# A change to a kernel

A Trainium2 kernel in raw Bass. Each change is traced through the code before it is run; then its result is given, and at the end why.

## The inputs

From the reference program:

~~~python
kernel_name = 'mk_perceiver_d2_seqx_r4_f7acd6'
~~~

The reference program's inputs, by name, type and shape:

~~~text
x: float32 [2, 256, 256]
ctx_1024: float32 [2, 4096, 256]
L0_xattn_Wq: float32 [256, 256]
L0_xattn_bq: float32 [256]
L0_xattn_Wk: float32 [256, 256]
L0_xattn_bk: float32 [256]
L0_attn_Wq: float32 [256, 256]
L0_attn_bq: float32 [256]
L0_attn_Wk: float32 [256, 256]
L0_attn_bk: float32 [256]
L0_attn_Wv: float32 [256, 256]
L0_attn_bv: float32 [256]
L0_attn_Wo: float32 [256, 256]
L0_attn_bo: float32 [256]
L0_attn_beta: float32 [1]
L0_ffn_cn_w1: float32 [256, 256]
L0_ffn_cn_b1: float32 [256]
L0_ffn_cn_w2: float32 [256, 128]
L0_ffn_cn_b2: float32 [128]
L0_ffn_cn_w3: float32 [128, 64]
L0_ffn_cn_b3: float32 [64]
L0_ffn_cn_w4: float32 [64, 1]
L0_ffn_cn_b4: float32 [1]
L0_ffn_gc_w1: float32 [256, 128]
L0_ffn_gc_b1: float32 [128]
L0_ffn_gc_w2: float32 [128, 64]
L0_ffn_gc_b2: float32 [64]
L0_ffn_gc_w3: float32 [64, 1]
L0_ffn_gc_b3: float32 [1]
L0_ffn_adaptive_range: float32 [1]
L1_xattn_Wq: float32 [256, 256]
L1_xattn_bq: float32 [256]
L1_xattn_Wk: float32 [256, 256]
L1_xattn_bk: float32 [256]
L1_xattn_Wv: float32 [256, 256]
L1_xattn_bv: float32 [256]
L1_attn_Q: float32 [16, 64, 256]
L1_attn_K: float32 [16, 64, 256]
L1_attn_VO: float32 [16, 256, 256]
L1_ffn_in_proj_w: float32 [768, 256]
L1_ffn_in_proj_b: float32 [768]
L1_ffn_out_proj_w: float32 [256, 256]
L1_ffn_out_proj_b: float32 [256]
L1_ffn_ln1_g: float32 [256]
L1_ffn_ln1_b: float32 [256]
L1_ffn_ln2_g: float32 [256]
L1_ffn_ln2_b: float32 [256]
L1_ffn_wg: float32 [256, 8]
L1_ffn_w1: float32 [8, 256, 1024]
L1_ffn_b1: float32 [8, 1024]
L1_ffn_w2: float32 [8, 1024, 256]
L1_ffn_b2: float32 [8, 256]
~~~

## The kernel

This version passes the check below. Parts that the changes do not touch are left out, as marked.

~~~python
from contextlib import ExitStack
from itertools import chain
import math
import numpy as np
import concourse.bass as bass
from concourse import mybir
ALU = mybir.AluOpType
ACT = mybir.ActivationFunctionType
AX = mybir.AxisListType
F32 = mybir.dt.float32
F16 = mybir.dt.float16
U32 = mybir.dt.uint32
P = 128
B, SEQ, D = 2, 256, 256
N = B * SEQ
NT = N // P
DC = D // P
# ... lines 18 to 32 left out
H2, D2 = 64, 4
# ... lines 34 to 40 left out
COL = {n: i for i, n in enumerate(COLS)}
# ... lines 42 to 59 left out
PE, ACTE, DVE = range(3)
# ... lines 61 to 101 left out
def side_steps(engine, L, half, steps):
    for which in range(2):
        for _ in range(SIDE_AT[L][which][engine].count(half)):
# ... lines 105 to 116 left out
def build(nc, x, ctx, consts, cols, w_x, w_a, w_ao, b_a, w_f1, w_f2, w_f3, w_f4, w_g1, w_g2, w_g3, w_y, w_yv, b_yv,
          w_l, w_vo, w_in, w_out, rows6, w_gate, w_e1, b_e1, w_e2, b_e2, consts6, out):
    with ExitStack() as stack:
# ... lines 120 to 122 left out
        def s(name):
            if name not in sems:
                sems[name] = stack.enter_context(nc.semaphore(name))
            return sems[name]
        ps = stack.enter_context(nc.psum_tensor("ps", [P, 8, 512], F32))
# ... lines 128 to 134 left out
        X = sb("X", [P, NT, D])
# ... lines 136 to 139 left out
        ident, tri, tris = const[:, 0, :], const[:, 1, :], const[:, 2, :]
# ... lines 141 to 154 left out
        S = arena[:, 0:SRING * CH].rearrange("p (n k) -> p n k", n=SRING)
# ... lines 156 to 159 left out
        xnT = work[:, 2560:3072].rearrange("p (c n) -> p c n", c=DC)
# ... lines 161 to 166 left out
        F2 = work[:, 0:2048].rearrange("p (t f) -> p t f", t=2)
        qk2 = [work[:, 3072:3584], work[:, 2048:2560]]
        v2 = work[:, 3584:4096].rearrange("p (t d) -> p t d", t=2)
        t2 = work[:, 2560:3072]
        s2 = sb("s2", [P, P])
# ... lines 172 to 175 left out
        xnT_of = lambda what, b: in_chunks(fX[b]) if what in "fy" else xnT
        qT_of = lambda what, b: in_chunks(fA[b]) if what == "y" else qT
        h1, h2, h3 = [in_chunks(a) for a in fA], fB, [a[0:64, 0:SEQ] for a in fA]
        th, cpl, tw = fB, fB, h1
# ... lines 180 to 187 left out
        wf1 = cut(2816, (DC, D))
# ... lines 189 to 233 left out
        id16 = s2[:, 0:64].bitcast(F16)
# ... lines 235 to 249 left out
        def queries_times_keys(engine, j):
            q = qkv[:, j:NT:2, 0:256].unsqueeze(2).broadcast_to([P, 2, 2, D])
            k = qkv[:, j:NT:2, 256:512].unsqueeze(1).broadcast_to([P, 2, 2, D])
            return engine.tensor_tensor(prods[j].rearrange("p (l m d) -> p l m d", l=2, m=2), q, k, ALU.mult)
        block = stack.enter_context(nc.Block())
        @block.sync
        def _(sp):
            sp.dma_start(X[:, 0:2, :], x_tiles[:, 0:2]).then_inc(s("x_in0"), 16)
# ... lines 258 to 266 left out
            for g in range(NG):
# ... lines 268 to 273 left out
                if g == 1:
                    sp.dma_start(X[:, 2:4, :], x_tiles[:, 2:4]).then_inc(s("x_in1"), 16)
# ... lines 276 to 279 left out
                if g == 6:
                    for dst, src in ((wf1, w_f1), (wf2, w_f2), (wf3, w_f3), (wg1, w_g1),
# ... lines 282 to 336 left out
            for b in range(B):
                sp.wait_ge(s("x_final"), b + 1)
                sp.dma_start(out_tiles[:, 2 * b:2 * b + 2], X[:, 2 * b:2 * b + 2, :]).then_inc(s("stored"), 16)
            sp.wait_ge(s("stored"), 16 * B)
        @block.tensor
        def _(pe):
            def keep_busy(n, to):
                o = ones[:, :].bitcast(F16)
                for _ in range(n):
                    pe.matmul(ps[:, to, 0:SEQ], o[:, 0:P], o, start=True, stop=True, skip_group_check=True)
# ... lines 347 to 353 left out
                        mm = pe.transpose(ps[:, side_banks(what, b)[0], (c * 2 + t) * P:(c * 2 + t + 1) * P],
                                          xn_of(what, b)[:, t, c * P:(c + 1) * P], ident)
                mm.then_inc(s("xn_turned"), 1)
            def project(what, b):
                k = (what == "y") * B + b
                b0, b1, b2 = side_banks(what)
                xnT, qT = xnT_of(what, b), qT_of(what, b)
                yield
                yield
                turn_norm(what, b)
                yield
                pe.wait_ge(s("xnT"), NORM[what, b] + 1)
                pe.wait_ge(s("wx_in"), 16 if what == "x" else 32)
                for e in range(DC):
                    for c in range(DC):
                        mm = pe.matmul(ps[:, b1, e * SEQ:(e + 1) * SEQ], wx[:, 0, c, e * P:(e + 1) * P], xnT[:, c, :],
                                       start=(c == 0), stop=(c == DC - 1))
                mm.then_inc(s("px_q"), 1)
                yield
                pe.wait_ge(s("qT"), k + 1)
                bk = COL[what + "_bk0"]
                for t in range(2):
                    for e in range(DC):
                        pe.matmul(ps[:, b0, t:t + 1], qT[:, e, t * P:(t + 1) * P], col[:, bk + e:bk + e + 1],
                                  start=(e == 0), stop=(e == DC - 1))
                for c in range(DC):
                    for e in range(DC):
                        mm = pe.matmul(ps[:, b2, c * SEQ:(c + 1) * SEQ], wx[:, 1, e, c * P:(c + 1) * P], qT[:, e, :],
                                       start=(e == 0), stop=(e == DC - 1))
                mm.then_inc(s("px_qt"), 1)
                yield
            def linear_attention(b):
                b0, b1, b2 = side_banks("a", b)
                yield
                yield
                turn_norm("a", b)
                yield
                pe.wait_ge(s("xnT"), NORM["a", b] + 1)
                pe.wait_ge(s("wa_in"), 48)
                lhs = lambda t, c: xnT[:, c, t * P:(t + 1) * P]
                for t in range(2):
                    for c in range(DC):
                        pe.matmul(ps[:, b1, t * D:(t + 1) * D], lhs(t, c), wa[:, c, 512:768], start=(c == 0), stop=(c == DC - 1))
                for t in range(2):
                    for c in range(DC):
                        mm = pe.matmul(ps[:, b0 if t == 0 else b2, :], lhs(t, c), wa[:, c, 0:512],
                                       start=(c == 0), stop=(c == DC - 1))
                    mm.then_inc(s("a_qkv"), 1)
                    yield
                for _ in range(LA_WAIT):
# ... lines 404 to 421 stand in the diff
                mm.then_inc(s("a_oT_ps"), 1)
                yield
                pe.wait_ge(s("a_oT"), b + 1)
                for t in range(2):
                    for c in range(DC):
                        mm = pe.matmul(ps[:, b1, t * D:(t + 1) * D], t2[:, (c * 2 + t) * P:(c * 2 + t + 1) * P], wao[:, c, :],
                                       start=(c == 0), stop=(c == DC - 1))
                mm.then_inc(s("a_out"), 1)
                yield
            def feed_forward(b):
                xnT = xnT_of("f", b)
                yield
                yield
                turn_norm("f", b)
                yield
                pe.wait_ge(s("xnT"), NORM["f", b] + 1)
                pe.wait_ge(s("wf_in"), 112)
                for i in range(CYCLES):
                    n = b * CYCLES + i
                    if i:
# ... lines 442 to 458 stand in the diff
                        pe.wait_ge(s("f_gs"), 3 * b + 1)
                        pe.matmul(ps[0:64, 7, 1:2], wg2, g1s, start=True, stop=True).then_inc(s("f_g"), 1)
                    yield
                    pe.wait_ge(s("f_h2"), n + 1)
                    pe.matmul(ps[0:64, 3, SEQ:2 * SEQ], wf3, h2[b], start=True, stop=True).then_inc(s("f_3"), 1)
                    if i == 0:
                        pe.wait_ge(s("f_gs"), 3 * b + 2)
                        pe.wait_ge(s("wrep"), 2)
                        pe.matmul(ps[:, 7, 2:3], wg3, g2s[0:64, :], start=True, stop=True).then_inc(s("f_g"), 1)
                    yield
                    pe.wait_ge(s("f_h3"), n + 1)
                    if i == 0:
                        pe.wait_ge(s("f_gs"), 3 * b + 3)
                    pe.matmul(ps[:, 7, SEQ:2 * SEQ], wf4, h3[b], start=True, stop=True).then_inc(s("f_4"), 1)
                    yield
                    yield
                pe.wait_ge(s("f_x"), (b + 1) * CYCLES)
                for t in range(2):
                    for c in range(DC):
                        mm = pe.transpose(ps[:, 2, (t * 2 + c) * P:(t * 2 + c + 1) * P], xnT[:, c, t * P:(t + 1) * P], ident)
                mm.then_inc(s("f_back"), 1)
                yield
            def prep(g):
                pe.wait_ge(s("ctx_hi"), g + 1)
                pe.wait_ge(s("ctx_lo"), g + 1)
                if g >= 1:
                    pe.wait_ge(s("ctT_hi"), g)
                    pe.wait_ge(s("ctT_lo"), g)
                for h in range(2):
                    to = ps[:, 2 + h, :].bitcast(F16).rearrange("p (t c k) -> p t c k", t=KT, c=DC)
                    for t in range(KT):
                        for c in range(DC):
                            mm = pe.transpose(to[:, t, c, :], CN[:, g * KT + t, h, c * P:(c + 1) * P],
                                              ident16[:, :])
                mm.then_inc(s("ctT_ps"), 1)
            def scores(L, u, c, midway):
                n, b = L * NJ + u * NCH + c, u // 2
                if c == 0 and u % 2 == 0:
                    pe.wait_ge(s("qt_lo"), B * L + b + 1)
                    pe.wait_ge(s("qt_hi"), B * L + b + 1)
                if L == 0:
                    g = b * NCH + c
                    if g < PE_TURNS:
                        pe.wait_ge(s("ctT_hi"), g + 1)
                        pe.wait_ge(s("ctT_lo"), g + 1)
                    elif u % 2 == 0:
                        pe.wait_ge(s("ctT_in%d" % (g % 2)), 16 * ((g - PE_TURNS) // 2 + 1))
                if n >= 2:
                    pe.wait_ge(s("score_copied"), n - 1)
                if c == 1 and u % 2 == 0 and L * NU + u:
# ... lines 509 to 583 left out
            def low_rank_attention():
                for b in range(B):
                    pe.wait_ge(s("xnT"), NORM["l", b] + 1)
                    for j in range(H5 // 2):
# ... lines 588 to 591 left out
                        for i in range(2):
                            for c in range(DC):
                                for k, (wh, xh) in enumerate(((0, 0), (0, 1), (1, 0))):
                                    mm = pe.matmul(ps[:, n % 4, i * SEQ:(i + 1) * SEQ], wl[:, j, wh, (2 * c + i) * P:(2 * c + i + 1) * P],
                                                   xT5[:, xh, c, b * SEQ:(b + 1) * SEQ], start=(c == 0 and k == 0),
# ... lines 597 to 600 left out
                def scores5(i):
# ... lines 602 to 604 left out
                    for p in range(2):
                        j, t = in_step(i, p)
                        for n, (qh, kh) in enumerate(((0, 0), (0, 1), (1, 0))):
                            for e in range(2):
                                r = slice(64 * e, 64 * e + 64)
                                mm = pe.matmul(ps[:, e, p * SEQ:(p + 1) * SEQ],
                                               QK5[r, qh, j, 0, b * SEQ + t * P:b * SEQ + (t + 1) * P],
                                               QK5[r, kh, j, 1, b * SEQ:(b + 1) * SEQ], start=(n == 0), stop=(n == 2))
# ... lines 613 to 623 left out
                def mix5(i):
# ... lines 625 to 628 left out
                    for d in range(DC):
                        n = 0
                        for u in range(2):
                            pu = slice(u * SEQ, (u + 1) * SEQ)
                            for xh, pt in ((0, pth), (1, pth), (0, ptl)):
                                mm = pe.matmul(ps[:, 4 + i % 2, d * SEQ:(d + 1) * SEQ], xl5[b][:, xh, u, d * P:(d + 1) * P],
# ... lines 635 to 740 left out
            def experts():
# ... lines 742 to 762 left out
                for g in range(E6 // 2):
                    to = ps[:, 2 + g, 0:SEQ].bitcast(F16)
# ... lines 765 to 791 left out
                def down(g):
# ... lines 793 to 797 left out
                    for half in range(2):
                        pe.wait_ge(s("m_hT"), 2 * g + 1 + half)
                        for f in range(half * FC // 2, (half + 1) * FC // 2):
# ... lines 801 to 828 left out
            for _ in range(4):
                next(first)
            prep(0)
            for _ in first:
                pass
            side0, attention1 = chain(linear_attention(0), feed_forward(0), project("y", 0)), linear_attention(1)
            attend(0, (project("x", 1), side0))
            between(PE, side0, attention1)
            side1, entry = chain(feed_forward(1), project("y", 1)), enter_low_rank()
            attend(1, (side1, entry))
            for _ in entry:
                pass
            low_rank_attention()
            last_attention()
            experts()
        @block.scalar
        def _(act):
            def project(what, b):
                k = (what == "y") * B + b
                yield
                yield
                yield
                yield
                act.wait_ge(s("px_qt"), k + 1)
                if k >= 2:
                    act.wait_ge(s("score"), (b + 1) * 2 * NCH)
                act.activation(qtl[:, 0, :, b * SEQ:(b + 1) * SEQ], bank(7, a=DC), ACT.Copy).then_inc(s("qt_hi"), 1)
                yield
            def linear_attention(b):
                yield
                yield
                yield
                yield
                for t in range(2):
                    yield
                    act.wait_ge(s("a_sub"), 2 * b + t + 1)
                    act.activation(qk2[t], qk2[t], ACT.Exp, scale=becol).then_inc(s("a_exp"), 1)
                for _ in range(LA_WAIT - 1):
                    yield
                for t in range(2):
                    yield
                    yield
                    yield
                act.wait_ge(s("a_oT_ps"), b + 1)
                act.activation(t2, ps[:, side_banks("a", b)[0], :], ACT.Copy).then_inc(s("a_oT"), 1)
                yield
                yield
            def feed_forward(b):
                yield
                yield
# ... lines 879 to 892 stand in the diff
                    yield
                    act.wait_ge(s("f_2"), n + 1)
                    act.activation(h2[b], ps[:, 3, 0:SEQ], ACT.Gelu, bias=C("cn_b2")).then_inc(s("f_h2"), 1)
                    if i == 0:
                        act.wait_ge(s("f_g"), 3 * b + 2)
                        act.activation(g2s[0:64, :], ps[0:64, 7, 1:2], ACT.Gelu, bias=C("gc_b2", 64)).then_inc(s("f_gs"), 1)
                    yield
                    act.wait_ge(s("f_3"), n + 1)
                    act.activation(h3[b], ps[0:64, 3, SEQ:2 * SEQ], ACT.Gelu, bias=C("cn_b3", 64)).then_inc(s("f_h3"), 1)
                    if i == 0:
                        act.wait_ge(s("f_g"), 3 * b + 3)
                        if b:
                            act.wait_ge(s("f_cA"), b)
                        act.activation(tg, ps[:, 7, 2:3], ACT.Tanh, bias=b3h, scale=0.5).then_inc(s("f_gs"), 1)
                    yield
                    act.wait_ge(s("f_4"), n + 1)
                    if n >= 1:
                        act.wait_ge(s("f_x"), n)
                    act.activation(th[b], ps[:, 7, SEQ:2 * SEQ], ACT.Tanh, bias=b4h, scale=0.5).then_inc(s("f_th"), 1)
                    yield
                    yield
                yield
            def cut_hi(g):
                act.wait_ge(s("ctx_in%d" % (g % 2)), 16 * (g // 2 + 1))
                act.activation(CN[:, g * KT:(g + 1) * KT, 0, :], stage[:, g % 2], ACT.Copy).then_inc(s("ctx_hi"), 1)
            def prep_out(g):
                act.wait_ge(s("ctT_ps"), g + 1)
                act.activation(CT[:, g * KT:(g + 1) * KT, 0], ps[:, 2, :].bitcast(F16).rearrange("p (t c k) -> p t c k", t=KT, c=DC),
                               ACT.Copy).then_inc(s("ctT_hi"), 1)
            def exp(L, u, c):
                j = L * NJ + u * NCH + c
                if c == 0:
                    act.wait_ge(s("ebias"), L * NU + u + 1)
                    act.wait_ge(s("score_copied"), L * NJ + (u + 1) * NCH)
                act.activation(S[:, j % SRING, :], S[:, j % SRING, :], ACT.Exp, bias=ebias[:, u:u + 1],
                               scale=SCALES[L], accum_out=ls[:, u, c:c + 1]).then_inc(s("exp"), 1)
            def pt_hi(L, u, c):
                j = L * NJ + u * NCH + c
                act.wait_ge(s("pt"), j + 1)
                if j >= PRING:
                    act.wait_ge(s("av"), j - PRING + 1)
                act.activation(PH[j % PRING], ps[:, 4 + j % 2, :], ACT.Copy).then_inc(s("pt_hi"), 1)
            def score_copy(L, u, c):
                n = L * NJ + u * NCH + c
                act.wait_ge(s("score"), n + 1)
                if n >= SRING:
                    act.wait_ge(s("pt"), n - SRING + 1)
                act.activation(S[:, n % SRING, :], ps[:, n % 2, :], ACT.Copy).then_inc(s("score_copied"), 1)
            def attend(L, side_of):
                order = ORDER
# ... lines 943 to 960 left out
            def xT_hi(b):
                act.wait_ge(s("xn_turned"), NORM["l", b] + 1)
                act.activation(xT5[:, 0, :, b * SEQ:(b + 1) * SEQ], bank(side_banks("l", b)[0], a=DC), ACT.Copy).then_inc(s("l_xT_hi"), 1)
# ... lines 964 to 973 left out
            def low_rank_attention():
# ... lines 975 to 980 left out
                for b in range(B):
                    cols = slice(b * SEQ, (b + 1) * SEQ)
# ... lines 983 to 991 left out
                def exp5(i):
# ... lines 993 to 995 left out
                    for t in range(2):
                        act.activation(P5[:, i % 2, t, :], ps[:, i % 2, t * SEQ:(t + 1) * SEQ], ACT.Exp, bias=nb5[:, i % 2, t:t + 1],
# ... lines 998 to 1028 left out
            def last_part():
# ... lines 1030 to 1040 left out
                    else:
                        for k in range(2):
                            act.activation(y1[:, 0, k:NT:2, :], x0[:, k:NT:2, :], ACT.Copy).then_inc(s("m_y1_hi"), 1)
                act.wait_ge(s("m_sub8"), 1)
                act.activation(e8, e8, ACT.Exp).then_inc(s("m_exp8"), 1)
                act.wait_ge(s("m_dis_ps"), 1)
                act.activation(disT[:, 0, :], ps[:, 0, :], ACT.Copy).then_inc(s("m_dis"), 1)
                for g in (0, 2):
                    act.wait_ge(s("m_ST_ps"), g + 1)
                    act.activation(ST[:, g, :], ps[:, 2 + g, 0:SEQ].bitcast(F16), ACT.Copy).then_inc(s("m_ST"), 1)
                for g in range(E6 // 2):
                    act.wait_ge(s("m_h_ps"), g + 1)
                    if g >= 2:
                        act.wait_ge(s("m_hT_ps"), g - 1)
                    act.activation(hh[g % 2][:, 0:512], ps[:, 0, :], ACT.Copy).then_inc(s("m_h"), 1)
                    if g:
                        y_hi(g - 1)
                y_hi(E6 // 2 - 1)
            C = lambda name, n=P: col[0:n, COL[name]:COL[name] + 1]
            act.wait_ge(s("const_in"), 32)
            act.activation(becol, C("beta"), ACT.Exp).then_inc(s("becol"), 1)
            act.wait_ge(s("becol"), 1)
            act.wait_ge(s("halves"), 1)
            cut_hi(0)
            cut_hi(1)
            prep_out(0)
            for _ in project("x", 0):
                pass
            side0, attention1 = chain(linear_attention(0), feed_forward(0), project("y", 0)), linear_attention(1)
            attend(0, (project("x", 1), side0))
            between(ACTE, side0, attention1)
            side1, entry = chain(feed_forward(1), project("y", 1)), enter_low_rank()
            attend(1, (side1, entry))
            for _ in entry:
                pass
            low_rank_attention()
            last_part()
        @block.gpsimd
        def _(pool):
            def layernorm(what, b):
                pool.wait_ge(s("var"), NORM[what, b] + 1)
                nh = col[:, COL["neghalf"]:COL["neghalf"] + 1].broadcast_to([P, 2])
                pool.tensor_tensor(rstd[:, :], mv[:, :, 1], nh, ALU.pow).then_inc(s("rstd"), 1)
            def linear_attention(b):
                layernorm("a", b)
                pool.wait_ge(s("xn"), NORM["a", b] + 1)
                pool.wait_ge(s("wa_in"), 48)
                xs = X[:, 2 * b:2 * b + 2, :]
                pool.tensor_tensor(xs, xs, ba[:, 768:1024].unsqueeze(1).broadcast_to([P, 2, D]), ALU.add).then_inc(s("x_bo"), 1)
                for t in range(2):
                    n = 2 * b + t
# ... lines 1092 to 1100 stand in the diff
                layernorm("x", b)
            for g in range(POOL_CUTS, NG):
                pool.wait_ge(s("ctx_in%d" % (g % 2)), 16 * (g // 2 + 1))
                pool.wait_ge(s("ctx_hi"), g + 1)
                if g == POOL_CUTS:
                    pool.wait_ge(s("ctx_lo"), g)
                pool.tensor_tensor(CN[:, g * KT:(g + 1) * KT, 1, :], stage[:, g % 2], CN[:, g * KT:(g + 1) * KT, 0, :],
                                   ALU.subtract).then_inc(s("ctx_lo"), 1)
            linear_attention(0)
            layernorm("f", 0)
            linear_attention(1)
            if Y0_AT > 1:
                layernorm("y", 0)
            layernorm("f", 1)
            layernorm("y", 1)
            layernorm("l", 0)
            for j in range(H5 // 2):
                pool.wait_ge(s("wl_hi"), j + 1)
                pool.tensor_tensor(wl[:, j, 1], wl_stage[:, j], wl[:, j, 0], ALU.subtract).then_inc(s("wl_lo"), 1)
            layernorm("l", 1)
            for h in range(H5):
                pool.wait_ge(s("vo_hi"), h + 1)
                pool.tensor_tensor(vo[:, h, 1], vo_stage[:, h % 4], vo[:, h, 0], ALU.subtract).then_inc(s("vo_lo"), 1)
            nh = col[:, COL["neghalf"]:COL["neghalf"] + 1].broadcast_to([P, 2])
            def biases(k, tiles):
                w = [P, tiles.stop - tiles.start, D]
                pool.wait_ge(s("w6_in"), 16 * 14)
                pool.wait_ge(s("xn_turned"), NORM["m", k] + 1)
                pool.tensor_tensor(x0[:, tiles, :], x0[:, tiles, :], b6o.unsqueeze(1).broadcast_to(w), ALU.add).then_inc(s("x_bo"), 1)
                pool.tensor_tensor(X[:, tiles, :], X[:, tiles, :], ln2b.unsqueeze(1).broadcast_to(w), ALU.add).then_inc(s("x_beta"), 1)
            layernorm("m", 0)
            biases(0, slice(0, 2))
            layernorm("m", 1)
            biases(1, slice(2, 3))
            pool.wait_ge(s("m_qkv0"), 6)
            queries_times_keys(pool, 0).then_inc(s("m_prod"), 1)
            layernorm("m", 2)
            for k, pair in enumerate((slice(0, NT, 2), slice(1, NT, 2), slice(0, 2), slice(2, 4))):
                pool.wait_ge(s("m_var"), k + 1)
                pool.tensor_tensor(rstd4[:, pair], mv4[:, pair, 1], nh, ALU.pow).then_inc(s("m_rstd"), 1)
                if k == 0:
                    biases(2, slice(3, 4))
        @block.vector
        def _(dve):
            steps = [0]
            def link(ins):
                steps[0] += 1
                ins.then_inc(s("dve_chain"), 1)
                dve.wait_ge(s("dve_chain"), steps[0])
            told = {}
            def publish(ins, name):
                told[name] = told.get(name, 0) + 1
                ins.then_inc(s(name), 1)
                dve.wait_ge(s(name), told[name])
            C = lambda name, n=P: col[0:n, COL[name]:COL[name] + 1]
            def layernorm(what, b, to=None, tiles=None):
# ... lines 1157 to 1161 left out
                for t, x in enumerate(tiles):
                    last = dve.bn_stats(bst[:, t, :], X[:, x, :])
# ... lines 1164 to 1172 left out
                for t, x in enumerate(tiles):
                    last = dve.tensor_scalar(to[:, t, :], X[:, x, :], mv[:, t, 0:1], rstd[:, t:t + 1],
                                             ALU.subtract, ALU.mult)
                last.then_inc(s("xn"), 1)
            def turned(what, b):
                k = NORM[what, b]
                dve.wait_ge(s("xn_turned"), k + 1)
                dve.tensor_copy(xnT_of(what, b), bank(side_banks(what, b)[0], a=DC)).then_inc(s("xnT"), 1)
            def project(what, b):
                k = (what == "y") * B + b
                b0, b1, b2 = side_banks(what)
                qT = qT_of(what, b)
                yield from layernorm(what, b)
                yield
                turned(what, b)
                yield
                dve.wait_ge(s("px_q"), k + 1)
                if k >= 1:
                    dve.wait_ge(s("px_qt"), k)
                for e in range(DC):
                    last = dve.tensor_scalar(qT[:, e, :], ps[:, b1, e * SEQ:(e + 1) * SEQ], C("%s_bq%d" % (what, e)), None, ALU.add)
                last.then_inc(s("qT"), 1)
                yield
                dve.wait_ge(s("px_qt"), k + 1)
                r = slice(2 * b, 2 * b + 2)
                if k >= 2:
                    dve.wait_ge(s("exp"), (b + 1) * 2 * NCH)
                link(dve.tensor_copy(rq[:, r], ps[:, b0, 0:2]))
                dve.tensor_scalar(rqs[:, r], rq[:, r], SCALES[k // 2], SHIFT, ALU.mult, ALU.add)
                dve.wait_ge(s("qt_hi"), k + 1)
                dve.tensor_tensor(qtl[:, 1, :, b * SEQ:(b + 1) * SEQ], bank(b2, a=DC), qtl[:, 0, :, b * SEQ:(b + 1) * SEQ],
                                  ALU.subtract).then_inc(s("qt_lo"), 1)
                yield
            def linear_attention(b):
                b0, b1, b2 = side_banks("a", b)
                dve.wait_ge(s("wa_in"), 48)
                yield from layernorm("a", b)
                yield
                turned("a", b)
                yield
                heads4 = lambda t: qk2[t].rearrange("p (g d) -> p g d", d=D2)
                for t in range(2):
                    n = 2 * b + t
                    dve.wait_ge(s("a_qkv"), n + 1)
                    dve.tensor_tensor(v2[:, t, :], ps[:, b1, t * D:(t + 1) * D], ba[:, 512:768], ALU.add)
                    link(dve.tensor_tensor(qk2[t], ps[:, b0 if t == 0 else b2, :], ba[:, 0:512], ALU.add))
                    yield
                    if n:
                        dve.wait_ge(s("a_sub"), n)
                    link(dve.tensor_reduce(s2[:, :], heads4(t), AX.X, ALU.max))
                    publish(dve.tensor_tensor(heads4(t), heads4(t), s2[:, :].unsqueeze(2).broadcast_to([P, P, D2]), ALU.subtract), "a_sub")
                yield
                for t in range(2):
                    dve.wait_ge(s("a_exp"), 2 * b + t + 1)
                    keys, ksum = heads4(t)[:, H2:2 * H2, :], s2[:, 0:H2]
                    link(dve.tensor_reduce(ksum, keys, AX.X, ALU.add))
                    link(dve.reciprocal(ksum, ksum))
                    publish(dve.tensor_tensor(keys, keys, ksum.unsqueeze(2).broadcast_to([P, H2, D2]), ALU.mult), "a_soft")
                    yield
                for _ in range(LA_WAIT - 3):
# ... lines 1233 to 1254 stand in the diff
                xs = X[:, 2 * b:2 * b + 2, :]
                dve.wait_ge(s("x_bo"), b + 1)
                link(dve.tensor_tensor(xs, xs, bank(b1, a=2), ALU.add))
                yield
            def feed_forward(b):
                xnT = xnT_of("f", b)
                dve.wait_ge(s("wf_in"), 112)
                if b == 0:
                    dve.tensor_copy(wf4, w41[:, 0:1].broadcast_to([64, P])).then_inc(s("wrep"), 1)
                    dve.tensor_copy(wg3, w41[:, 1:2].broadcast_to([64, P])).then_inc(s("wrep"), 1)
                yield from layernorm("f", b)
                yield
                turned("f", b)
                dve.wait_ge(s("xnT"), NORM["f", b] + 1)
                dve.tensor_reduce(gsum, xnT, AX.X, ALU.add).then_inc(s("f_sum"), 1)
                yield
                for i in range(CYCLES):
                    n = b * CYCLES + i
                    for _ in range(4):
                        yield
                    if i == 0:
                        dve.wait_ge(s("f_gs"), 3 * b + 3)
                        dve.tensor_scalar(cA, tg, cA7, 0.1, ALU.mult, ALU.add).then_inc(s("f_cA"), 1)
                        dve.wait_ge(s("f_cA"), b + 1)
                    dve.wait_ge(s("f_th"), n + 1)
                    link(dve.tensor_scalar(cpl[b], th[b], cB, cA, ALU.mult, ALU.add))
                    dve.scalar_tensor_tensor(tw[b][:, 0, :], xnT[:, 1, :], C("sgn0"), cpl[b], ALU.mult, ALU.mult)
                    link(dve.scalar_tensor_tensor(tw[b][:, 1, :], xnT[:, 0, :], C("sgn1"), cpl[b], ALU.mult, ALU.mult))
                    publish(dve.tensor_tensor(xnT, xnT, tw[b], ALU.add), "f_x")
                    yield
                dve.wait_ge(s("f_back"), b + 1)
                xs = X[:, 2 * b:2 * b + 2, :]
                link(dve.tensor_tensor(xs, xs, bank(2, a=2), ALU.add))
                yield
            def cut_lo(g):
                if g >= POOL_CUTS:
                    return
                dve.wait_ge(s("ctx_in%d" % (g % 2)), 16 * (g // 2 + 1))
                dve.wait_ge(s("ctx_hi"), g + 1)
                dve.tensor_tensor(CN[:, g * KT:(g + 1) * KT, 1, :], stage[:, g % 2], CN[:, g * KT:(g + 1) * KT, 0, :],
                                  ALU.subtract).then_inc(s("ctx_lo"), 1)
            def prep_out(g):
                dve.wait_ge(s("ctT_ps"), g + 1)
                dve.tensor_copy(CT[:, g * KT:(g + 1) * KT, 1].rearrange("p t c k -> p t (c k)").bitcast(U32),
                                ps[:, 3, :].bitcast(U32).rearrange("p (t k) -> p t k", t=KT)).then_inc(s("ctT_lo"), 1)
            def score_max(L, u, c):
                n = L * NJ + u * NCH + c
                dve.wait_ge(s("score_copied"), n + 1)
                dve.tensor_reduce(mx[:, u, c:c + 1], S[:, n % SRING, :], AX.X, ALU.max).then_inc(s("score_max"), 1)
                if c < NCH - 1:
                    return
                dve.wait_ge(s("score_max"), n + 1)
                link(dve.tensor_reduce(mrow[:, u:u + 1], mx[:, u, :], AX.X, ALU.max))
                link(dve.tensor_scalar(negb[:, u:u + 1], mrow[:, u:u + 1], rq[:, u:u + 1], -SCALES[L], ALU.add, ALU.mult))
# ... lines 1309 to 1315 left out
            def finish(L, u):
                dve.wait_ge(s("exp"), L * NJ + (u + 1) * NCH)
                link(dve.tensor_reduce(lsum[:, u:u + 1], ls[:, u, :], AX.X, ALU.add))
                link(dve.reciprocal(rl[:, u:u + 1], lsum[:, u:u + 1]))
                dve.wait_ge(s("av"), L * NJ + (u + 1) * NCH)
                if L == 0:
                    xs = X[:, u, :]
                    link(dve.scalar_tensor_tensor(xs, ps[:, acc_bank(u), 0:D], rl[:, u:u + 1], xs, ALU.mult, ALU.add))
                    publish(dve.scalar_tensor_tensor(xs, ps[:, acc_bank(u), D:2 * D], rl[:, u:u + 1], xs, ALU.mult, ALU.add), "acc_free")
                else:
                    if u:
                        dve.wait_ge(s("y_onT_ps"), u)
                    link(dve.tensor_scalar(on, ps[:, acc_bank(u), 0:D], rl[:, u:u + 1], None, ALU.mult))
                    dve.scalar_tensor_tensor(on, ps[:, acc_bank(u), D:2 * D], rl[:, u:u + 1], on, ALU.mult, ALU.add).then_inc(s("y_on"), 1)
# ... lines 1330 to 1332 left out
            def finish_v(u):
                dve.wait_ge(s("y_v"), u + 1)
                dve.wait_ge(s("wyv_in"), 32)
                xs = X[:, u, :]
                link(dve.tensor_tensor(xs, xs, ps[:, 6, D:2 * D], ALU.add))
                publish(dve.tensor_tensor(xs, xs, byv, ALU.add), "acc_free")
# ... lines 1339 to 1365 left out
            def x_turned(b):
                dve.wait_ge(s("l_xT_hi"), b + 1)
                cols = slice(b * SEQ, (b + 1) * SEQ)
                dve.tensor_tensor(xT5[:, 1, :, cols], bank(side_banks("l", b)[0], a=DC), xT5[:, 0, :, cols], ALU.subtract)\
                    .then_inc(s("xnT"), 1)
# ... lines 1371 to 1378 left out
            def low_rank_attention():
# ... lines 1380 to 1382 left out
                for b in range(B):
                    cols = slice(b * SEQ, (b + 1) * SEQ)
# ... lines 1385 to 1392 left out
                def max5(i):
                    dve.wait_ge(s("l_score%d" % (i % 2)), i // 2 + 1)
                    for t in range(2):
                        dve.tensor_scalar(neg5[:, i % 2, t, :], ps[:, i % 2, t * SEQ:(t + 1) * SEQ], -1.0 / 16, 3.0e38, ALU.mult, ALU.min,
# ... lines 1397 to 1401 left out
                def norm5(i):
                    dve.wait_ge(s("l_exp"), 2 * i + 2)
                    link(dve.reciprocal(l5[:, i % 2, :], l5[:, i % 2, :]))
                    for t in range(2):
                        o = dve.tensor_scalar(P5[:, i % 2, t, :], P5[:, i % 2, t, :], l5[:, i % 2, t:t + 1], 1024.0, ALU.mult, ALU.mult)
                    o.then_inc(s("l_norm"), 1)
                def leave(b, tiles, done):
                    dve.wait_ge(s("l_vo"), done)
                    xs = X[:, 2 * b + tiles.start:2 * b + tiles.stop, :]
                    publish(dve.scalar_tensor_tensor(xs, bank(6 + b, a=2)[:, tiles, :], 1.0 / (1024 * VO_SCALE), xs, ALU.mult, ALU.add), "x5")
# ... lines 1412 to 1470 left out
            def scores6(j):
                link(dve.tensor_reduce(sc[:, j].rearrange("p l m h -> p (l m h)"), prods[j].rearrange("p (g d) -> p g d", d=HD6),
                                       AX.X, ALU.add))
                both = smx[:, j].unsqueeze(2).broadcast_to([P, 2, 2, H6])
                link(dve.tensor_tensor(smx[:, j], sc[:, j, :, 0, :], sc[:, j, :, 1, :], ALU.max))
                publish(dve.tensor_tensor(sc[:, j], sc[:, j], both, ALU.subtract), "m_sub")
            def values6(j):
                both = smx[:, j].unsqueeze(2).broadcast_to([P, 2, 2, H6])
# ... lines 1479 to 1481 left out
                link(dve.tensor_tensor(sc[:, j], sc[:, j], both, ALU.mult))
                part = prods[j][:, 0:512].rearrange("p (l d) -> p l d", l=2)
                for m in range(2):
                    a = sc[:, j, :, m, :].unsqueeze(3).broadcast_to([P, 2, H6, HD6])
                    v = qkv[:, 2 * m + j, 512:768].rearrange("p (h d) -> p h d", h=H6).unsqueeze(1).broadcast_to([P, 2, H6, HD6])
                    to = o6[:, j:NT:2, :] if m == 0 else part
                    o = dve.tensor_tensor(to.rearrange("p l (h d) -> p l h d", h=H6), a, v, ALU.mult)
                link(o)
                publish(dve.tensor_tensor(o6[:, j:NT:2, :], o6[:, j:NT:2, :], part, ALU.add), "m_o")
# ... lines 1491 to 1505 left out
            def norm_apply(a, k, tiles, g, to, beta):
                for t in tiles:
                    o = dve.scalar_tensor_tensor(a[:, t, :], a[:, t, :], mv4[:, t, 0:1], g, ALU.subtract, ALU.mult)
# ... lines 1509 to 1511 left out
                for t in tiles:
                    o = dve.scalar_tensor_tensor(to[:, t, :], a[:, t, :], rstd4[:, t:t + 1], beta(t), ALU.mult, ALU.add)
                yield o
            def last_attention():
# ... lines 1516 to 1521 left out
                publish(next(first_norm), "m_y1")
# ... lines 1523 to 1526 left out
                publish(next(second_norm), "m_y1")
            def experts():
# ... lines 1529 to 1532 left out
                by_e = lambda a: a.unsqueeze(2).broadcast_to([P, NT, E6])
                by_t = lambda a: a.unsqueeze(1).broadcast_to([P, NT, E6])
                link(dve.tensor_copy(lg, ps[:, 6, 0:NT * E6].rearrange("p (t e) -> p t e", t=NT)))
                link(dve.tensor_reduce(m8, lg, AX.X, ALU.max))
                dve.tensor_tensor(e8, lg, by_e(m8), ALU.subtract).then_inc(s("m_sub8"), 1)
                link(dve.tensor_tensor(t8, lg, by_e(m8), ALU.is_equal))
                link(dve.tensor_tensor(t8, t8, by_t(rev), ALU.mult))
                link(dve.tensor_reduce(mw, t8, AX.X, ALU.max))
                publish(dve.tensor_tensor(oh, t8, by_e(mw), ALU.is_equal), "m_oh")
                link(dve.tensor_tensor(u8, oh, by_t(e64), ALU.mult))
                link(dve.tensor_reduce(head, u8, AX.X, ALU.add))
                dve.wait_ge(s("m_cum"), 1)
                link(dve.tensor_tensor(t8, ps[:, 7, 0:NT * E6].rearrange("p (t e) -> p t e", t=NT), oh, ALU.mult))
                link(dve.tensor_reduce(slot, t8, AX.X, ALU.add))
                dve.tensor_scalar(over, slot, float(CAP), 4096.0, ALU.is_ge, ALU.mult)
# ... lines 1548 to 1552 left out
                link(dve.tensor_reduce(gate, e8, AX.X, ALU.add))
# ... lines 1554 to 1557 left out
                for g in (1, 3):
                    dve.wait_ge(s("m_ST_ps"), g + 1)
                    dve.wait_ge(s("m_ST"), g)
                    dve.tensor_copy(ST[:, g, :].bitcast(U32), ps[:, 2 + g, 0:SEQ].bitcast(U32)).then_inc(s("m_ST"), 1)
# ... lines 1562 to 1568 left out
                def hT_out(g):
                    dve.wait_ge(s("m_hT_ps"), g + 1)
                    for f in range(2):
                        bias = b1c[:, 2 * g:2 * g + 2, 4 * f:4 * f + 4].rearrange("p e f -> p f e").unsqueeze(3)\
                            .broadcast_to([P, 4, 2, 64])
                        dve.tensor_tensor(hT[g % 2][:, 4 * f:4 * f + 4, :].rearrange("p f (e n) -> p f e n", e=2),
                                          ps[:, 2 + f, :].rearrange("p (f e n) -> p f e n", f=4, e=2), bias, ALU.add)\
                            .then_inc(s("m_hT"), 1)
                def y_out(g):
                    dve.wait_ge(s("m_y_ps"), g + 1)
                    publish(dve.tensor_tensor(ys, ps[:, 4, 0:D], b2r[:, g, :], ALU.add), "m_ys")
# ... lines 1580 to 1587 left out
                for b in range(B):
                    dve.wait_ge(s("m_comb"), b + 1)
                    tiles = (2 * b, 2 * b + 1)
                    for t in tiles:
                        o = dve.scalar_tensor_tensor(x0[:, t, :], ps[:, 6 + b, (t % 2) * D:(t % 2 + 1) * D], gate[:, t:t + 1],
                                                     x0[:, t, :], ALU.mult, ALU.add)
# ... lines 1594 to 1596 left out
                for b in range(B):
                    last_norm = norm_apply(x0, 2 + b, (2 * b, 2 * b + 1), ln2g, X, lambda t: X[:, t, :])
# ... lines 1599 to 1603 left out
            dve.tensor_scalar(b4h, C("cn_b4"), 0.5, None, ALU.mult)
            dve.tensor_scalar(cA7, C("ar"), 0.7, None, ALU.mult)
            dve.tensor_scalar(cB, C("ar"), 0.3, None, ALU.mult)
            dve.tensor_scalar(b3h, C("gc_b3"), 0.5, None, ALU.mult).then_inc(s("halves"), 1)
# ... lines 1608 to 1628 left out
def lay_out(x, ctx_1024, **w):
# ... lines 1630 to 1635 left out
    rep = lambda v: np.broadcast_to(v, (P,))
# ... lines 1637 to 1662 left out
    a["consts6"] = np.broadcast_to(cat([np.arange(512), 8 - np.arange(8), CAP * np.arange(8)]).astype(np.float32), (P, 528))
    return {n: np.ascontiguousarray(v) for n, v in a.items()}
def kernel(**inputs):
# ... lines 1666 to 1673 left out
    return r.results[0]["out"].reshape(B, SEQ, D)
~~~

## The check

Each version is built for the chip and then run in the instruction-level simulator with its race detector on. The run must end, and the outputs must be finite and agree with the reference within bounds. A version can fail by a data race, a semaphore race, a deadlock, NaN or inf, wrong values, a read of memory that it has not written, or a refusal by the build. The simulator fills memory that was never written with NaN and refuses most reads of bytes that still belong to an earlier tile.

## Change 1, to the kernel above

~~~diff
--- before.py
+++ after.py
@@ -404,18 +404,16 @@
                     yield
                 for t in range(2):
                     pe.wait_ge(s("a_F"), 2 * b + t + 1)
-                    if t:
-                        pe.wait_ge(s("a_o"), 2 * b + 1)
                     for i, (o, f) in enumerate(((ps[:, b0, :], lambda r: F2[:, r, 0:512]), (ps[:, b1, :], lambda r: F2[:, r, 512:1024]),
                                                 (ps[:, b2, 0:D], lambda r: qk2[r][:, D:2 * D]))):
                         if t:
+                            pe.wait_ge(s("a_o"), 8 * b + i + 1)
                             pe.matmul(o, ones[:, :], f(0), start=True, stop=False)
-                        mm = pe.matmul(o, tri, f(t), start=(t == 0), stop=True)
-                    mm.then_inc(s("a_cum"), 1)
-                    yield
-                    yield
-                    yield
-                pe.wait_ge(s("a_o"), 2 * b + 2)
+                        pe.matmul(o, tri, f(t), start=(t == 0), stop=True).then_inc(s("a_cum"), 1)
+                    yield
+                    yield
+                    yield
+                pe.wait_ge(s("a_o"), 8 * b + 8)
                 for c in range(DC):
                     for t in range(2):
                         mm = pe.transpose(ps[:, b0, (c * 2 + t) * P:(c * 2 + t + 1) * P], v2[:, t, c * P:(c + 1) * P], ident)
@@ -442,17 +440,17 @@
                         pe.wait_ge(s("f_x"), n)
                     for m in range(2):
                         for c in range(DC):
-                            mm = pe.matmul(ps[:, 2, m * SEQ:(m + 1) * SEQ], wf1[:, c, m * P:(m + 1) * P], xnT[:, c, :],
-                                           start=(c == 0), stop=(c == DC - 1))
-                    mm.then_inc(s("f_1"), 1)
+                            mm = pe.matmul(ps[:, 7, 0:SEQ] if m and i else ps[:, 2, m * SEQ:(m + 1) * SEQ],
+                                           wf1[:, c, m * P:(m + 1) * P], xnT[:, c, :], start=(c == 0), stop=(c == DC - 1))
+                        mm.then_inc(s("f_1"), 1)
                     if i == 0:
                         pe.wait_ge(s("f_sum"), b + 1)
                         for c in range(DC):
                             mm = pe.matmul(ps[:, 7, 0:1], wg1[:, c, :], gsum[:, c:c + 1], start=(c == 0), stop=(c == DC - 1))
                         mm.then_inc(s("f_g"), 1)
                     yield
-                    pe.wait_ge(s("f_h1"), n + 1)
                     for c in range(2):
+                        pe.wait_ge(s("f_h1"), 2 * n + c + 1)
                         mm = pe.matmul(ps[:, 3, 0:SEQ], wf2[:, c, :], h1[b][:, c, :], start=(c == 0), stop=(c == 1))
                     mm.then_inc(s("f_2"), 1)
                     if i == 0:
@@ -879,14 +877,14 @@
                 yield
                 for i in range(CYCLES):
                     n = b * CYCLES + i
-                    act.wait_ge(s("f_1"), n + 1)
                     if n >= 1:
                         act.wait_ge(s("f_2"), n)
                     if i == 0:
-                        act.wait_ge(s("a_cum"), 2 * b + 2)
+                        act.wait_ge(s("a_cum"), 6 * b + 6)
                     for m in range(2):
-                        o = act.activation(h1[b][:, m, :], ps[:, 2, m * SEQ:(m + 1) * SEQ], ACT.Gelu, bias=C("cn_b1_%d" % m))
-                    o.then_inc(s("f_h1"), 1)
+                        act.wait_ge(s("f_1"), 2 * n + (m + 1 if i else 2))
+                        act.activation(h1[b][:, m, :], ps[:, 7, 0:SEQ] if m and i else ps[:, 2, m * SEQ:(m + 1) * SEQ], ACT.Gelu,
+                                       bias=C("cn_b1_%d" % m)).then_inc(s("f_h1"), 1)
                     if i == 0:
                         act.wait_ge(s("f_g"), 3 * b + 1)
                         act.activation(g1s, ps[:, 7, 0:1], ACT.Gelu, bias=C("gc_b1"), scale=1.0 / SEQ).then_inc(s("f_gs"), 1)
@@ -1092,9 +1090,9 @@
                     if b and t == Y0_AT:
                         layernorm("y", 0)
                     pool.wait_ge(s("a_soft"), n + 1)
-                    f4 = F2[:, t, :].rearrange("p (h a d) -> p h a d", a=D2, d=D2)
-                    k4 = qk2[t][:, D:2 * D].rearrange("p (h a) -> p h a", a=D2).unsqueeze(3).broadcast_to([P, H2, D2, D2])
-                    v4 = v2[:, t, :].rearrange("p (h d) -> p h d", d=D2).unsqueeze(2).broadcast_to([P, H2, D2, D2])
+                    f4 = F2[:, t, :].rearrange("p (h d a) -> p h d a", a=D2, d=D2)
+                    k4 = qk2[t][:, D:2 * D].rearrange("p (h a) -> p h a", a=D2).unsqueeze(2).broadcast_to([P, H2, D2, D2])
+                    v4 = v2[:, t, :].rearrange("p (h d) -> p h d", d=D2).unsqueeze(3).broadcast_to([P, H2, D2, D2])
                     pool.tensor_tensor(f4, k4, v4, ALU.mult).then_inc(s("a_F"), 1)
             pool.wait_ge(s("const_in"), 32)
             for b in range(B):
@@ -1233,22 +1231,21 @@
                     yield
                 for t in range(2):
                     n = 2 * b + t
-                    dve.wait_ge(s("a_cum"), n + 1)
                     q4 = qk2[t][:, 0:D].rearrange("p (h a) -> p h a", a=D2)
-                    t4 = t2.rearrange("p (h a d) -> p h a d", a=D2, d=D2)
+                    t4 = t2.rearrange("p (h d a) -> p h d a", a=D2, d=D2)
                     for half in range(2):
                         hs = slice(half * 32, half * 32 + 32)
-                        cum = ps[:, (b0, b1)[half], :].rearrange("p (h a d) -> p h a d", a=D2, d=D2)
-                        link(dve.tensor_tensor(t4, cum, q4[:, hs, :].unsqueeze(3).broadcast_to([P, 32, D2, D2]), ALU.mult))
-                        link(dve.tensor_reduce(v2[:, t, half * P:(half + 1) * P].rearrange("p (h d) -> p h d", d=D2),
-                                               t2.rearrange("p (h a d) -> p h d a", a=D2, d=D2), AX.X, ALU.add))
+                        cum = ps[:, (b0, b1)[half], :].rearrange("p (h d a) -> p h d a", a=D2, d=D2)
+                        dve.wait_ge(s("a_cum"), 3 * n + half + 1)
+                        publish(dve.tensor_tensor(t4, cum, q4[:, hs, :].unsqueeze(2).broadcast_to([P, 32, D2, D2]), ALU.mult), "a_o")
+                        link(dve.tensor_reduce(v2[:, t, half * P:(half + 1) * P], t2.rearrange("p (g a) -> p g a", a=D2), AX.X, ALU.add))
                         yield
-                    link(dve.tensor_tensor(t2[:, 0:D], ps[:, b2, 0:D], qk2[t][:, 0:D], ALU.mult))
+                    dve.wait_ge(s("a_cum"), 3 * n + 3)
+                    publish(dve.tensor_tensor(t2[:, 0:D], ps[:, b2, 0:D], qk2[t][:, 0:D], ALU.mult), "a_o")
                     link(dve.tensor_reduce(s2[:, 0:H2], t2[:, 0:D].rearrange("p (h a) -> p h a", a=D2), AX.X, ALU.add))
                     link(dve.reciprocal(s2[:, 0:H2], s2[:, 0:H2]))
                     v3 = v2[:, t, :].rearrange("p (h d) -> p h d", d=D2)
-                    dve.tensor_tensor(v3, v3, s2[:, 0:H2].unsqueeze(2).broadcast_to([P, H2, D2]), ALU.mult)\
-                        .then_inc(s("a_o"), 1)
+                    publish(dve.tensor_tensor(v3, v3, s2[:, 0:H2].unsqueeze(2).broadcast_to([P, H2, D2]), ALU.mult), "a_o")
                     yield
                 yield
                 dve.wait_ge(s("a_out"), b + 1)
~~~

### Trace

1. Hunks in diff order.
- PE `linear_attention`: the `a_o` wait moves inside the bank loop (`8 * b + i + 1`), `a_cum` rises per bank group, and the last wait becomes `8 * b + 8`. Banks are b0, b1, b2.
- PE `feed_forward`: `f_1` rises once per m. For m=1 and i>0 the output moves from bank 2 to `ps[:, 7, 0:SEQ]`. The `f_h1` wait moves per c.
- ACT `feed_forward`: `f_1`, `a_cum` and `f_h1` counts follow, and the m=1 read uses bank 7.
- Pool: F2's inner layout changes from (h a d) to (h d a).
- DVE: waits on `a_cum` per bank, publishes `a_o` four times per t, and uses the new layout for product and reduce.

2. `a_cum` counts. PE increments once for each of three i, for two t and two b, so 6 per b and 12 in all. DVE waits `3 * n + half + 1` and `3 * n + 3`: n=0 gives 1, 2, 3; n=1 gives 4, 5, 6; n=3 gives 10, 11, 12. ACT waits `6 * b + 6`, 6 then 12. Each DVE target names exactly the group whose bank is read: b0, b1, b2. The increment sits on the `tri` matmul, the closing one of each group, and matmuls complete in program order.

3. `a_o` counts. DVE publishes half 0, half 1, the denominator product and the final scaling: 4 per t, 8 per b. PE at t=1 waits 8b+1, 8b+2, 8b+3 before its `start=True` write to b0, b1, b2. At b=0 these are the t=0 reads of b0, b1 and b2; at b=1 they are 9, 10, 11, following 8 left by b=0. `publish` keeps `told` in step because every printed `a_o` increment passes through it. The transposes wait for 8 or 16, the final scaling of t=1.

4. Can PE and DVE now meet in a bank? At t=0 DVE reads b0 after `a_cum` 1 while PE writes b1 and b2. At t=1 PE writes b0 after `a_o` 1 while DVE reads b1. The Trainium skill's page on PSUM makes a collision a matter of bank × quadrant, and these are separate banks. DVE's t=1 read of b0 needs `a_cum` 4, after PE's last write there. The transposes into b0 follow the end of all reads. No pair remains on one bank.

5. SBUF under the earlier start. DVE can write `v2[:, t, 0:128]` while PE still runs i=1 and i=2. PE's operands there are F2 and `qk2[r][:, D:2 * D]`, not v2. Pool reads `v2[:, t, :]` to make F2[t], but `a_cum` 3n+1 follows PE's `a_F` wait for that tile, so the Pool read has ended. DVE reads only the query half of qk2.
F2 at work 0:2048, qk2 at 2048:2560 and 3072:3584, and t2 at 2560:3072 do not overlap.

6. Reuse of t2 by DVE: the half 0 product is published with its own wait, then the reduce reads t2 and is linked, then half 1 overwrites t2. The third product follows the half 1 link; its reduce is linked into s2, then the reciprocal is linked. Every same-engine read after write has a semaphore wait, as the Trainium skill's VectorE page demands. ACT writes t2 only after `a_oT_ps`, behind `a_o` 8b+8.

7. Layout. Pool: `f4[h,d,a]`, keys `[h,1,a]` through `unsqueeze(2)`, values `[h,d,1]` through `unsqueeze(3)`; product k[h,a]·v[h,d]. The cumulative matmul works column by column, so order is kept. DVE views 512 columns as 32×4×4 with d before a and multiplies q `[32,1,4]`. The reduce over a views t2 as 128 groups of 4 with g = h·4+d, and writes 128 adjacent values into `v2[:, t, half * P:(half + 1) * P]`, which is (h d) order. The denominator path keeps (h a). Shapes and values agree.

8. `f_1` counts. PE raises it twice per n. ACT at i=0 waits 2n+2 for both m, since both halves share bank 2: PE has finished there before ACT reads. At i=1, n=1, ACT waits 3 for bank 2 and 4 for bank 7. After 3, PE writes only bank 7 while ACT reads bank 2.

9. `f_h1`: ACT raises it twice per n; PE waits 2n+1 before c=0 and 2n+2 before c=1. The f2 matmul targets bank 3, while ACT is on bank 2 (i=0) or 7 (i>0). ACT's overwrite of `h1[b][:, 0, :]` comes after `f_2` ≥ n, meaning PE has read the previous h1. The `a_cum` wait still precedes the first h1 write, in case fA overlaps F2.

10. Does bank 7 have a live reader when m=1 is written? At i≥1 PE has passed `f_x` ≥ n. That publication follows DVE's wait on `f_th`, whose ACT instruction read `ps[:, 7, SEQ:2 * SEQ]`. The gate columns 0, 1, 2 are also finished: `f_gs` 3b+3 precedes the first coupling, hence the first `f_x`. So `start=True` clears no open group.
Later in that cycle, the f4 matmul writes bank 7 after `f_h3`, which ACT raises after both h1 reads. It touches columns 256:512 and leaves 0:256 alone.

11. Bank 2 at the next cycle: PE's m=0 write waits `f_x`, which follows ACT's bank 2 reads through f_2, f_3, f_4 and f_th. The closing transposes wait `(b + 1) * CYCLES`, also after those reads.

12. Deadlock? In attention PE waits only for earlier products than it did before, each needing an already issued `a_cum`. In feed-forward ACT needs `f_1` 2n+2 at i=0 and PE issues both before waiting on `f_h1`. The yield counts on all engines are unchanged, so the side work interleaves as before. No circle forms.

13. Unprinted parts: `side_banks`, the attend order and the use of `keep_busy`, which writes columns 0:SEQ of a bank, are left out. Bank 7 is already held by feed-forward throughout its cycles through f4 and th, but columns 0:256 are newly live from m=1 to the ACT read. No printed line puts another writer in that window.

14. Semaphore races: `a_cum` and `f_1` are raised by PE alone, `a_o` by DVE alone, `f_h1` by ACT alone, each in order, so no wait can be met by a different increment. The riskiest new access is the m=1 write to bank 7, closed by `pe.wait_ge(s("f_x"), n)`, with its read closed by `f_1` at 2n+2. The forecast is that the version passes, with small doubt left by the unprinted scheduling.

Verdict before the run: it passes the check (chance of passing: 90 in 100).

### Result

The version passed the check. It also gave the right result on a Trainium2 chip.

## Why change 1 passed

A near version failed with a data race:

~~~text
PsumBankConflict: PSUM bank conflict (core 0): Activation READ(ps) and the earlier PE WRITE(ps) both use PSUM bank 2, partitions 0-31, and nothing orders them: the earlier instruction is PE instruction #685 and engine Activation is only synchronized with PE instructions through #683.
Prior Instruction I-1108 :  PE Matmult out=[dt.float32@ps_set+1280:[[4096, 128], [1, 256]]] in=[dt.float32@arena_set+5888:[[8192, 128], [1, 256]], dt.float32@wts_set+3200:[[4224, 128], [1, 128]]] start_tensor_calc=False stop_tensor_calc=True tile_size=(128, 128) tile_position=(0, 0)  update:S[f_1]++1
[cut]
~~~

From that version to this one:

~~~diff
--- before.py
+++ after.py
@@ -441,6 +441,6 @@
                     for m in range(2):
                         for c in range(DC):
-                            mm = pe.matmul(ps[:, 2, m * SEQ:(m + 1) * SEQ], wf1[:, c, m * P:(m + 1) * P], xnT[:, c, :],
-                                           start=(c == 0), stop=(c == DC - 1))
+                            mm = pe.matmul(ps[:, 7, 0:SEQ] if m and i else ps[:, 2, m * SEQ:(m + 1) * SEQ],
+                                           wf1[:, c, m * P:(m + 1) * P], xnT[:, c, :], start=(c == 0), stop=(c == DC - 1))
                         mm.then_inc(s("f_1"), 1)
                     if i == 0:
@@ -883,6 +883,7 @@
                         act.wait_ge(s("a_cum"), 6 * b + 6)
                     for m in range(2):
-                        act.wait_ge(s("f_1"), 2 * n + m + 1)
-                        act.activation(h1[b][:, m, :], ps[:, 2, m * SEQ:(m + 1) * SEQ], ACT.Gelu, bias=C("cn_b1_%d" % m)).then_inc(s("f_h1"), 1)
+                        act.wait_ge(s("f_1"), 2 * n + (m + 1 if i else 2))
+                        act.activation(h1[b][:, m, :], ps[:, 7, 0:SEQ] if m and i else ps[:, 2, m * SEQ:(m + 1) * SEQ], ACT.Gelu,
+                                       bias=C("cn_b1_%d" % m)).then_inc(s("f_h1"), 1)
                     if i == 0:
                         act.wait_ge(s("f_g"), 3 * b + 1)
~~~

The easiest place to break is bank 2, once `f_1` rises per half. In the near version both halves stayed in bank 2 and ACT waited only `2 * n + m + 1`. ACT could then read half 0 while PE wrote half 1.

The message shows this. PE #685 writes `ps_set+1280`, which is 2·512 + 256, the second half of bank 2, and it raises `f_1`. ACT was ordered only through #683. The halves use different columns, but the Trainium skill's PSUM page counts a collision by bank × quadrant, and the checker applies the same rule.

This version closes it in two ways. At i=0 the expression `(m + 1 if i else 2)` makes both reads wait for 2n+2, after both halves are written. At i>0 half 1 goes to `ps[:, 7, 0:SEQ]`, so ACT in bank 2 and PE in bank 7 are apart. Bank 7's previous `th` read is finished there: `pe.wait_ge(s("f_x"), n)` follows DVE's wait on that cycle's `f_th`. At i=0 bank 7 is instead taken by the gate matmul, and half 1 stays in bank 2.

In attention, each t=1 bank write waits for its own reader through `8 * b + i + 1`.

The trace in hindsight. The forecast was right, and step 8 decided it, with step 10 for bank 7.
Step 12 is false in "PE waits only for earlier products than it did before": the wait before the transposes, old `2 * b + 2` and new `8 * b + 8`, names the same event, the final scaling of t=1. Only the t=1 waits name earlier events. Its finding of no cycle stands.
Steps 4 and 13 rest on the left-out `side_banks` and attend order. ACT's `project` copies `bank(7, a=DC)`, and `project("x", 1)` runs beside `side0`, so its distance from the new bank 7 window is not printed. The check's pass and the correct chip result settle that doubt for this schedule.

To carry over. When a semaphore that covered a whole PSUM bank is split into one increment per half, check that the consumer of the first half cannot read while the producer writes the second half in the same bank and quadrant. Where a half moves to another bank, check that bank's last reader too.
